# A change to a kernel

A Trainium2 kernel in raw Bass. Each change is traced through the code before it is run; then its result is given, and at the end why.

## The kernel

This version passes the check below. Parts that the changes do not touch are left out, as marked.

~~~python
from contextlib import ExitStack
import concourse.bass as bass
from concourse import mybir
ALU = mybir.AluOpType
ACT = mybir.ActivationFunctionType
AX = mybir.AxisListType.X
F32 = mybir.dt.float32
F32R = mybir.dt.float32r
BF16 = mybir.dt.bfloat16
I32 = mybir.dt.int32
P = 128
def macaron_kernel(nc, x_in, W_qkv, b_qkv, W_o, b_o, gate_w, w_up, w_down, expert_bias,
                   Wq, Wk, Wv, f_gate, f_up, f_down, out, stages=("moe0", "attn0", "moe1", "ffn0", "attn1", "ffn1")):
    NB, S, D = x_in.shape
    TPB = S // P
    NPAIR = NB // 2
    NE, HID, _ = w_up.shape
    CPE = HID // P
    CH = NE * CPE
    NPR = b_qkv.shape[0] // 3 // P
    DH = P // 2
    HD = NPR * P
    F = f_gate.shape[0]
    FT = -(-F // P)
# ... lines 25 to 31 left out
    with ctx:
        def sb(name, shape, dt=F32):
            return ctx.enter_context(nc.sbuf_tensor(name, shape, dt))
        def psum(name, shape, dt=F32):
# ... lines 36 to 38 left out
        def sems(prefix, names):
            return {n: sem(f"{prefix}_{n}") for n in names.split()}
        bank = [psum(f"bank{i}", [P, 512]) for i in range(8)]
        x = sb("x_res", [P, NB * TPB, D])
        ident = sb("ident", [P, P])
        ident_bf = sb("ident_bf", [P, P], BF16)
        upT_hi = sb("upT_hi", [P, CH, P], F32R)
        upT_lo = sb("upT_lo", [P, CH, P], F32R)
        downT = sb("downT", [P, CH, D])
        gateT_hi = sb("gateT_hi", [P, NE], F32R)
        gateT_lo = sb("gateT_lo", [P, NE], F32R)
        ebias = sb("ebias", [P, NE])
        tri = sb("tri", [P, NE, NE])
        pick = sb("pick", [3 * NE, NE, P], BF16)
# ... lines 53 to 55 left out
        bqk = sb("bqk", [P, NPR, 3])
        bv = sb("bv", [P, HD])
        woT = sb("woT", [P, NPR, D])
        bo = sb("bo", [P, 1])
        fgT = sb("fgT", [P, F])
        fuT = sb("fuT", [P, F])
        fdT = sb("fdT", [P, FT, D])
# ... lines 63 to 72 left out
        stage = carve((2 * CH + 1 + 3 * NPR + NPR) * P).rearrange("p (t d) -> p t d", d=P)
        fstage = carve(3 * FT * P)
        fs_v, fs_e = carve(3 * FT * P), carve(3 * FT * P)
# ... lines 76 to 79 left out
        f_x, f_xv, f_xe = carve(S), carve(S), carve(S)
        f_sg = [carve(F) for _ in range(2)]
        f_h = [carve(F) for _ in range(2)]
        f_v = [carve(F) for _ in range(2)]
        f_e = [carve(F) for _ in range(2)]
        f_q = [carve(FT * P) for _ in range(2)]
        f_xT = [carve(S), sb("f_xT1", [P, S])[:, :]]
        f_qT = [carve(FT * P).rearrange("p (c t) -> p c t", c=FT) for _ in range(2)]
        a_q = [carve(S) for _ in range(2)]
        a_k = [carve(S) for _ in range(2)]
        a_v = [carve(S).rearrange("p (t d) -> p t d", d=D) for _ in range(2)]
        a_p = [carve(S) for _ in range(2)]
        a_pT = [carve(S).rearrange("p (t d) -> p t d", d=D) for _ in range(2)]
        a_y = [carve(S) for _ in range(2)]
        NBK = 3 * FT * P // BLK
        bmax = [sb(f"bmax{i}", [P, NBK]) for i in range(2)]
        bscale = [sb(f"bscale{i}", [P, NBK]) for i in range(2)]
        bnudged = [sb(f"bnudged{i}", [P, NBK]) for i in range(2)]
        binv = [sb(f"binv{i}", [P, NBK]) for i in range(2)]
        xmax = sb("xmax", [P, S // BLK])
        xscale = sb("xscale", [P, S // BLK])
        xnudged = sb("xnudged", [P, S // BLK])
        xinv = sb("xinv", [P, S // BLK])
# ... lines 103 to 106 left out
        q_hi = [sb(f"q_hi{i}", [P, S], F32R) for i in range(2)]
        q_lo = [sb(f"q_lo{i}", [P, S], F32R) for i in range(2)]
        k_hi = [sb(f"k_hi{i}", [P, S], F32R) for i in range(2)]
        k_lo = [sb(f"k_lo{i}", [P, S], F32R) for i in range(2)]
# ... lines 111 to 114 left out
        zT = [sb(f"zT{i}", [P, S]) for i in range(2)]
# ... lines 116 to 120 left out
        yT_hi = [sb(f"yT_hi{i}", [P, S], F32R) for i in range(2)]
        yT_lo = [sb(f"yT_lo{i}", [P, S], F32R) for i in range(2)]
        exp_l = sb("exp_l", [P, TPB, NE])
        den = sb("den", [P, TPB, NE])
        score = sb("score", [P, TPB, NE])
        biased = sb("biased", [P, TPB, NE])
        beats = sb("beats", [P, TPB, NE, NE])
        ties = sb("ties", [P, TPB, NE, NE])
        rank = sb("rank", [P, TPB, NE])
        wsel = sb("wsel", [P, TPB, NE])
        wrest = sb("wrest", [P, TPB, NE])
        w3 = sb("w3", [P, TPB, 3, NE], BF16)
        w3T = [sb(f"w3T{i}", [3 * NE, S], BF16) for i in range(2)]
        wb = [sb(f"wb{i}", [P, S]) for i in range(2)]
# ... lines 135 to 143 stand in the diff
            "moe": "stat dch pch rstd yn yT hi lo logit expl pden srec pool redu rank w3 w3Tp w3T u t h d bc wb acc oT outT",
            "attn0": "dch stat pch rstd yn yT hi lo vp misc pq pk hiq hik loq lok s max exp inv vs z zc o oT outT",
            "ffn": "dch stat pch rstd yn yT xq xT g sg u hc0 hc1 hq hT hTc o acc pad",
            "attn1": "dch stat pch rstd yn yT yc pq qc pk kc pv vc s m max exp inv pt ptc o acc",
        }
        M = {}
        own = {}
        for name in stages:
            kind = name if name in kinds else name[:-1]
            if kind not in own:
                own[kind] = [sems(kind, kinds[kind]), 0]
# ... lines 155 to 179 stand in the diff
            blocks = y.shape[1] // BLK
            yb, vb, eb, qb = (t.rearrange("p (b k) -> p b k", k=BLK) for t in (y, val, exp, q))
            wide = [P, blocks, BLK]
            over = lambda t: t[:, 0:blocks].rearrange("p (b a) -> p b a", a=1).broadcast_to(wide)
            MAGIC = 1.5 * 2.0 ** 22
            return [
                lambda: vec.tensor_reduce(mx[:, 0:blocks], yb, AX, ALU.max, apply_absolute_value=True),
                lambda: vec.tensor_scalar(sc[:, 0:blocks], mx[:, 0:blocks], 1.0 / 6.0, 1e-12, ALU.mult, ALU.max),
                lambda: vec.tensor_scalar(nud[:, 0:blocks], sc[:, 0:blocks], 1.0 + 2.0 ** -21, None, ALU.mult),
                lambda: vec.reciprocal(inv[:, 0:blocks], nud[:, 0:blocks]),
                lambda: pool.tensor_tensor(vb, yb, over(inv), ALU.mult),
                lambda: vec.tensor_scalar(exp.bitcast(I32), val.bitcast(I32), 0x7F800000, None, ALU.bitwise_and),
                lambda: vec.tensor_scalar(exp, exp, 1.0, None, ALU.max),
                lambda: vec.scalar_tensor_tensor(val, exp, MAGIC, val, ALU.mult, ALU.add),
                lambda: vec.scalar_tensor_tensor(val, exp, -MAGIC, val, ALU.mult, ALU.add),
                lambda: pool.tensor_tensor(qb, vb, over(sc), ALU.mult),
# ... lines 196 to 218 stand in the diff
            for w, src in enumerate((Wq, Wk, Wv)):
                sp.dma_start(wqk1[:, w, :], src).then_inc(load["w1"], 16)
        def setup_gpsimd(pool):
            pool.memset(ident[:, :], 0.0).then_inc(setup["id_zero"], 1)
            pool.memset(tri[:, :, :], 1.0).then_inc(setup["id_zero"], 1)
            pool.memset(pick[:, :, :], 0.0).then_inc(setup["id_zero"], 1)
            pool.memset(mask_kq[:, :], 0.0).then_inc(setup["id_zero"], 1)
            pool.memset(mask_qk[:, :], 0.0).then_inc(setup["id_zero"], 1)
            pool.memset(minus_half[:, :], -0.5).then_inc(setup["consts"], 1)
            pool.wait_ge(setup["id_zero"], 5)
            pool.affine_select(out=ident[:, :], in_=ident[:, :], compare_op=ALU.not_equal, fill=1.0,
                               base=0, pattern=[[-1, P]], channel_multiplier=1).then_inc(setup["id"], 1)
            pool.affine_select(out=tri[:, :, :], in_=tri[:, :, :], compare_op=ALU.is_gt, fill=0.0,
                               base=0, pattern=[[1, NE], [-1, NE]], channel_multiplier=0).then_inc(setup["tri"], 1)
            pool.affine_select(out=mask_kq[:, :], in_=mask_kq[:, :], compare_op=ALU.is_ge, fill=NEG,
                               base=0, pattern=[[1, P]], channel_multiplier=-1).then_inc(setup["mask"], 1)
            pool.affine_select(out=mask_qk[:, :], in_=mask_qk[:, :], compare_op=ALU.is_ge, fill=NEG,
                               base=0, pattern=[[-1, P]], channel_multiplier=1).then_inc(setup["mask"], 1)
            for k in range(3):
                if k:
                    pool.wait_ge(setup["pick"], k)
                pool.affine_select(out=pick[:, :, :], in_=pick[:, :, :], compare_op=ALU.not_equal, fill=1.0,
# ... lines 241 to 310 stand in the diff
            for t in range(TPB):
                dve.wait_ge(s["dch"], T.of(links, n, t + 1))
                if t == 0:
                    dve.wait_ge(s["rstd"], T.of(1, n))
# ... lines 315 to 317 left out
        def ln_norm(dve, s, T, n):
            dve.wait_ge(s["rstd"], T.of(1, n + 1))
            dve.wait_ge(s["yT"], T.of(1, n))
            for t in range(TPB):
                nc.vector.tensor_scalar(yn[:, t, :], x[:, T.tile(n, t), :], mv[:, t, 0:1], rstd[:, t:t + 1],
                                        ALU.subtract, ALU.mult).then_inc(s["yn"], 1)
        def ln_rstd(pool, s, T, n, rms=False):
            links = 6 if rms else 1
            k = 0
            def link(ins):
                nonlocal k
                k += 1
                ins.then_inc(s["pch"], 1)
# ... lines 331 to 345 left out
        G = 2 * CH
# ... lines 347 to 359 left out
        def moe_vector(dve, name):
            s, base = M[name]
            LINKS = 8
            def prep_lo(T, n):
                dve.wait_ge(s["hi"], T.at(2, n + 1))
                nc.vector.tensor_tensor(yT_lo[n % 2][:, :], bank[7][:, :], yT_hi[n % 2][:, :].bitcast(F32),
                                        ALU.subtract).then_inc(s["lo"], 1)
            def prep_sigmoid(T, n):
# ... lines 368 to 370 left out
            def prep_rank(T, n):
                dve.wait_ge(s["pool"], T.at(2, n + 1))
                base = n * LINKS + TPB
                bi = biased[:, :, :].rearrange("p t (a e) -> p t a e", a=1).broadcast_to([P, TPB, NE, NE])
                bj = biased[:, :, :].rearrange("p t (e a) -> p t e a", a=1).broadcast_to([P, TPB, NE, NE])
                tr = tri[:, :, :].rearrange("p (a j) i -> p a j i", a=1).broadcast_to([P, TPB, NE, NE])
# ... lines 377 to 379 left out
                nc.vector.tensor_tensor(ties[:, :, :, :], ties[:, :, :, :], tr, ALU.mult).then_inc(s["dch"], 1)
# ... lines 381 to 385 left out
            def chunk(T, g):
                dve.wait_ge(s["u"], T.at(G, g + 1))
                dve.wait_ge(s["wb"], T.at(2 * NE, g // CPE + 1))
                dve.wait_ge(s["h"], T.at(G, max(0, g - 2)))
# ... lines 390 to 397 left out
            def body(T, last):
                for g in range(G):
                    for n, o in ((1, 0), (2, CH)):
# ... lines 401 to 406 left out
                        if g == o + 6:
                            prep_lo(T, n)
                        if g == o + 9:
                            prep_sigmoid(T, n)
# ... lines 411 to 424 stand in the diff
        def moe_gpsimd(pool, name):
            s, base = M[name]
            STEPS = 6
            def prep(T, n):
                k = 0
                def link(ins):
                    nonlocal k
                    k += 1
                    ins.then_inc(s["w3"], 1)
# ... lines 434 to 441 left out
                eb = ebias[:, :].rearrange("p (a e) -> p a e", a=1).broadcast_to([P, TPB, NE])
# ... lines 443 to 450 left out
                link(nc.gpsimd.tensor_tensor(wrest[:, :, :], wsel[:, :, :], w3[:, :, 0, :], ALU.subtract))
                alone(pool)
                link(nc.gpsimd.tensor_copy(w3[:, :, 1, :], wrest[:, :, :]))
                link(nc.gpsimd.tensor_tensor(wsel[:, :, :], wrest[:, :, :], w3[:, :, 1, :], ALU.subtract))
                alone(pool)
                nc.gpsimd.tensor_copy(w3[:, :, 2, :], wsel[:, :, :]).then_inc(s["rank"], 1)
                assert k == STEPS
            def body(T, last):
# ... lines 459 to 465 stand in the diff
            s, base = M[name]
            def prep_hi(T, n):
                act.wait_ge(s["yT"], T.at(2, n + 1))
                act.wait_ge(s["u"], T.at(G, max(0, (n - 1) * CH)))
                nc.scalar.activation(yT_hi[n % 2][:, :], bank[7][:, :], ACT.Copy).then_inc(s["hi"], 1)
            def prep_exp(T, n):
                act.wait_ge(s["logit"], T.at(2, n + 1))
                act.wait_ge(s["pden"], T.at(2, n))
                nc.scalar.activation(exp_l[:, :, :], bank[7][:, 0:TPB * NE], ACT.Exp, scale=-1.0).then_inc(s["expl"], 1)
            def prep_w3T(T, n):
                act.wait_ge(s["w3Tp"], T.at(2, n + 1))
                act.wait_ge(s["bc"], T.at(2 * NE, max(0, (n - 1) * NE)))
                nc.scalar.activation(w3T[n % 2][:, :], bank[7][0:3 * NE, 0:S // 2].bitcast(BF16), ACT.Copy).then_inc(s["w3T"], 1)
            def bcast(T, e):
                act.wait_ge(s["bc"], T.at(2 * NE, e + 1))
                act.wait_ge(s["t"], T.at(G, max(0, CPE * (e - 1))))
                nc.scalar.activation(wb[e % 2][:, :], bank[5][:, :], ACT.Copy).then_inc(s["wb"], 1)
            def square(T, g):
                act.wait_ge(s["t"], T.at(G, g + 1))
                act.wait_ge(s["d"], T.at(G, max(0, g - 2)))
                nc.scalar.activation(hbuf[g % 3][:, :], tbuf[g % 3][:, :], ACT.Square).then_inc(s["h"], 1)
            def evac(T, n):
                act.wait_ge(s["d"], T.at(G, (n + 1) * CH))
                act.wait_ge(s["outT"], T.at(2, n))
                nc.scalar.activation(oT[:, :], bank[3 + n][:, :], ACT.Copy, scale=0.5).then_inc(s["oT"], 1)
            def body(T, last):
                bcast(T, 0)
                for g in range(G):
                    for n, o in ((1, 0), (2, CH)):
                        if n == 2 and last:
                            continue
                        if g == o + 5:
                            prep_hi(T, n)
                        if g == o + 8:
                            prep_exp(T, n)
                        if g == o + 13:
                            prep_w3T(T, n)
                    if g % CPE == CPE - 1 and g + 1 < G:
                        bcast(T, (g + 1) // CPE)
# ... lines 505 to 513 stand in the diff
            s, base = M[name]
            def prep_transpose(T, n):
                pe.wait_ge(s["yn"], T.at(2 * TPB, (n + 1) * TPB))
                pe.wait_ge(s["w3T"], T.at(2, n))
                for t in range(TPB):
                    last = nc.tensor.transpose(bank[7][:, t * P:(t + 1) * P], yn[:, t, :], ident[:, :])
                last.then_inc(s["yT"], 1)
            def prep_logits(T, n):
                pe.wait_ge(s["lo"], T.at(2, n + 1))
                for t in range(TPB):
                    o = bank[7][:, t * NE:(t + 1) * NE]
                    ts = slice(t * P, (t + 1) * P)
                    nc.tensor.matmul(o, yT_hi[n % 2][:, ts], gateT_hi[:, :], start=True, stop=False)
                    nc.tensor.matmul(o, yT_hi[n % 2][:, ts], gateT_lo[:, :], start=False, stop=False)
                    last = nc.tensor.matmul(o, yT_lo[n % 2][:, ts], gateT_hi[:, :], start=False, stop=True)
                last.then_inc(s["logit"], 1)
            def prep_w3(T, n):
                pe.wait_ge(s["rank"], T.at(2, n + 1))
                pe.wait_ge(s["expl"], T.at(2, n + 1))
                dst = bank[7][0:3 * NE, 0:S // 2].bitcast(BF16)
                for t in range(TPB):
                    last = nc.tensor.transpose(dst[:, t * P:(t + 1) * P], w3[:, t, :, :].rearrange("p a e -> p (a e)"),
                                               ident_bf[:, :])
                last.then_inc(s["w3Tp"], 1)
            def bcast(T, e):
                if e % NE == 0:
                    pe.wait_ge(s["w3T"], T.at(2, e // NE + 1))
                pe.wait_ge(s["wb"], T.at(2 * NE, e))
                nc.tensor.matmul(bank[5][:, :], pick[:, e % NE, :], w3T[e // NE % 2][:, :], start=True, stop=True)\
                    .then_inc(s["bc"], 1)
            def up(T, g):
                n, c = g // CH, g % CH
                if c == 0:
                    pe.wait_ge(s["lo"], T.at(2, n + 1))
                pe.wait_ge(s["t"], T.at(G, max(0, g - 2)))
                o = bank[g % 3][:, :]
                nc.tensor.matmul(o, upT_hi[:, c, :], yT_hi[n][:, :], start=True, stop=False)
                nc.tensor.matmul(o, upT_hi[:, c, :], yT_lo[n][:, :], start=False, stop=False)
                nc.tensor.matmul(o, upT_lo[:, c, :], yT_hi[n][:, :], start=False, stop=True).then_inc(s["u"], 1)
            def down(T, g):
                n, c = g // CH, g % CH
                pe.wait_ge(s["h"], T.at(G, g + 1))
                if c == 0:
                    pe.wait_ge(s["oT"], T.at(2, 0))
                nc.tensor.matmul(bank[3 + n][:, :], downT[:, c, :], hbuf[g % 3][:, :], start=c == 0, stop=c == CH - 1)\
                    .then_inc(s["d"], 1)
            def out_transpose(T, n):
                pe.wait_ge(s["oT"], T.at(2, n + 1))
                pe.wait_ge(s["acc"], T.at(2, n))
                for t in range(TPB):
                    last = nc.tensor.transpose(bank[6][:, t * P:(t + 1) * P], oT[:, t * P:(t + 1) * P], ident[:, :])
                last.then_inc(s["outT"], 1)
            def body(T, last):
                bcast(T, 0)
                for g in range(G):
                    for n, o in ((1, 0), (2, CH)):
                        if n == 2 and last:
                            continue
                        if g == o + 4:
                            prep_transpose(T, n)
                        if g == o + 7:
                            prep_logits(T, n)
                        if g == o + 12:
                            prep_w3(T, n)
                    up(T, g)
                    if g % CPE == CPE - 1 and g + 1 < G:
                        bcast(T, (g + 1) // CPE)
                    if g >= 2:
# ... lines 582 to 593 stand in the diff
            body(Turn(0, batches, base), True, False)
            with eng.Fori(1, n - 1) as i:
                body(Turn(i, batches, base), False, False)
            body(Turn(n - 1, batches, base), False, True)
        def active(jj, count, first, last):
            return (jj >= 0 or not first) and jj < count
        def before(k, first):
            return max(0, k) if first else k
        G0 = 2 * NPR
# ... lines 603 to 606 left out
        def attn0_tensor(pe):
            s = M["attn0"]
            def transposes(T, n, use):
                pe.wait_ge(s["yn"], T.of(TPB, n + 1))
                pe.wait_ge(s["misc"], use)
                for t in range(TPB):
                    last = nc.tensor.transpose(bank[7][:, t * P:(t + 1) * P], yn[:, t, :], ident[:, :])
                last.then_inc(s["yT"], 1)
            def v_group(T, n, j, use):
                t, half = j % TPB, j // TPB
                if j == 0:
                    pe.wait_ge(s["lo"], T.of(1, n + 1))
                pe.wait_ge(s["misc"], use)
                ts, hs = slice(t * P, (t + 1) * P), slice(half * S, (half + 1) * S)
# ... lines 621 to 624 left out
            def project(T, g, c):
                n, p = g // NPR, g % NPR
                if p == 0 and c == 0:
                    pe.wait_ge(s["lo"], T.of(1, n + 1))
                pe.wait_ge(s["lok" if c else "loq"], T.at(G0, g))
                ws = slice(p * P, (p + 1) * P)
# ... lines 631 to 635 left out
            def scores(T, g, m, first):
# ... lines 637 to 642 left out
                rows, ks, qs = slice(h * DH, (h + 1) * DH), slice(kt * P, (kt + 1) * P), slice(kt * P, S)
                o = bank[c % 3][:, 0:S - kt * P]
                kh, kl, qh, ql = (t[g % 2][rows, u] for t, u in ((k_hi, ks), (k_lo, ks), (q_hi, qs), (q_lo, qs)))
# ... lines 646 to 649 left out
            def attend(T, g, kt):
# ... lines 651 to 654 left out
                for h in range(2):
                    last = nc.tensor.matmul(bank[5][h * DH:(h + 1) * DH, kt * P:S], vscaled[g % 2][:, 2 * kt + h, :],
# ... lines 657 to 659 left out
            def output(T, g):
                p = g % NPR
                pe.wait_ge(s["zc"], T.at(G0, g + 1))
                if p == 0:
                    pe.wait_ge(s["oT"], T.at(2, g // NPR))
                nc.tensor.matmul(bank[6][:, :], woT[:, p, :], zT[g % 2][:, :], start=p == 0, stop=p == NPR - 1)\
                    .then_inc(s["o"], 1)
            def out_transpose(T, n, use, split):
                pe.wait_ge(s["oT"], T.at(2, n + 1))
                pe.wait_ge(s["misc"], use)
                pe.wait_ge(s["lo"], T.at(2, split))
                for t in range(TPB):
                    last = nc.tensor.transpose(bank[7][:, t * P:(t + 1) * P], oT[:, t * P:(t + 1) * P], ident[:, :])
                last.then_inc(s["outT"], 1)
            def body(T, first, last_turn):
# ... lines 675 to 679 left out
                for g in range(G0):
                    for m in range(T0):
# ... lines 682 to 686 left out
                        if m == 1 and g == NPR + 1 and not last_turn:
                            transposes(T, 2, misc(0))
                        if m == 1 and g == NPR + 2:
# ... lines 690 to 698 left out
                        if m in (3, 6) and NPR + 3 <= g < NPR + 3 + VG // 2 and not last_turn:
                            v_group(T, 2, 2 * (g - NPR - 3) + m // 6, misc())
                        if m >= T0 - TPB and (g >= 1 or not first):
                            attend(T, g - 1, m - (T0 - TPB))
                if last_turn:
                    output(T, G0 - 2)
                    for kt in range(TPB):
                        attend(T, G0 - 1, kt)
                    output(T, G0 - 1)
# ... lines 708 to 713 stand in the diff
            project(Turn(0), 0, 0)
            project(Turn(0), 0, 1)
            steps(pe, 2, body)
        def attn0_vector(dve):
            s = M["attn0"]
            def split_y(T, n):
                dve.wait_ge(s["hi"], T.of(1, n + 1))
                nc.vector.tensor_tensor(yT_lo[n % 2][:, :], bank[7][:, :], yT_hi[n % 2][:, :].bitcast(F32), ALU.subtract)\
                    .then_inc(s["lo"], 1)
            def v_bias(T, n, j):
                t, half = j % TPB, j // TPB
                dve.wait_ge(s["vp"], T.of(VG, n, j + 1))
                if j == 0:
                    dve.wait_ge(s["vs"], T.at(G0, max(0, (n - 1) * NPR)))
                nc.vector.tensor_tensor(v[n % 2][:, t, half * S:(half + 1) * S], bank[7][:, :],
                                        bv[:, half * S:(half + 1) * S], ALU.add).then_inc(s["misc"], 1)
            def split(T, g, c):
                dve.wait_ge(s["hik" if c else "hiq"], T.at(G0, g + 1))
                hi, lo = (k_hi, k_lo) if c else (q_hi, q_lo)
                nc.vector.scalar_tensor_tensor(lo[g % 2][:, :], bank[3 + c][:, :], bqk[:, g % NPR, c:c + 1],
                                               hi[g % 2][:, :].bitcast(F32), ALU.add, ALU.subtract)\
                    .then_inc(s["lok" if c else "loq"], 1)
            def tile_max(T, g, m):
                c = T0 * g + m
                dve.wait_ge(s["s"], T.at(T0 * G0, c + 1))
                nc.vector.tensor_reduce(nmax[g % 2][:, m:m + 1], bank[c % 3][:, 0:S - m // 2 * P], AX, ALU.max, negate=True)\
# ... lines 740 to 748 left out
            def body(T, first, last_turn):
                for g in range(G0):
                    for m in range(T0):
                        tile_max(T, g, m)
                        if m == 1:
# ... lines 754 to 757 left out
                            if g == NPR and not last_turn:
# ... lines 759 to 761 left out
                        if m == 5 and g == NPR and not last_turn:
# ... lines 763 to 765 left out
                        if m == 3 and g == NPR + 1 and not last_turn:
                            split_y(T, 2)
                        if m == 3 and g == NPR + 2:
# ... lines 769 to 771 left out
                        if m == 3 and (g + 1 < G0 or not last_turn):
                            split(T, g + 1, 0)
                        if m == 5 and (g + 1 < G0 or not last_turn):
                            split(T, g + 1, 1)
                        if m in (4, 7) and 3 <= g < 3 + VG // 2:
                            v_bias(T, 1, 2 * (g - 3) + m // 7)
                        if m in (4, 7) and NPR + 3 <= g < NPR + 3 + VG // 2 and not last_turn:
                            v_bias(T, 2, 2 * (g - NPR - 3) + m // 7)
                if last_turn:
                    inverse(T, G0 - 1)
                    add_out(T, 1)
# ... lines 783 to 788 stand in the diff
            split(Turn(0), 0, 0)
            split(Turn(0), 0, 1)
            steps(dve, 2, body)
            dve.wait_ge(s["misc"], NB * (1 + VG))
            nc.vector.engine_nop().then_inc(done["attn0"], 1)
        def attn0_scalar(act):
            s = M["attn0"]
            def round_y(T, n):
                act.wait_ge(s["yT"], T.of(1, n + 1))
                act.wait_ge(s["pk"], T.at(G0, max(0, (n - 1) * NPR)))
                nc.scalar.activation(yT_hi[n % 2][:, :], bank[7][:, :], ACT.Copy).then_inc(s["hi"], 1)
            def rounded(T, g, c):
                act.wait_ge(s["pk" if c else "pq"], T.at(G0, g + 1))
                hi = k_hi if c else q_hi
                nc.scalar.activation(hi[g % 2][:, :], bank[3 + c][:, :], ACT.Identity, bias=bqk[:, g % NPR, c:c + 1])\
                    .then_inc(s["hik" if c else "hiq"], 1)
            def exponent(T, g, m, first):
# ... lines 806 to 809 left out
                nc.scalar.activation(prob[g % 2][:, h, ROWS[kt]:ROWS[kt + 1]], bank[c % 3][:, 0:S - kt * P], ACT.Exp,
                                     bias=nmax[g % 2][:, m:m + 1], accum_out=sums[g % 2][:, m:m + 1]).then_inc(s["exp"], 1)
            def copy_z(T, g, first):
                act.wait_ge(s["z"], T.at(G0, g + 1))
                act.wait_ge(s["o"], T.at(G0, before(g - 1, first)))
                nc.scalar.activation(zT[g % 2][:, :], bank[5][:, :], ACT.Copy).then_inc(s["zc"], 1)
            def evac(T, n):
                act.wait_ge(s["o"], T.at(G0, (n + 1) * NPR))
                act.wait_ge(s["outT"], T.at(2, n))
                nc.scalar.activation(oT[:, :], bank[6][:, :], ACT.Identity, bias=bo[:, :]).then_inc(s["oT"], 1)
            def body(T, first, last_turn):
                for g in range(G0):
                    for m in range(T0):
# ... lines 823 to 827 left out
                        if m == 2 and g == NPR + 1 and not last_turn:
# ... lines 829 to 833 left out
                        if m == 5 and g == NPR + 1:
# ... lines 835 to 841 left out
            act.wait_ge(after("attn0"), 1)
# ... lines 843 to 845 left out
            steps(act, 2, body)
        def attn0_gpsimd(pool):
            s = M["attn0"]
            def scale_v(T, g, first):
                pool.wait_ge(s["inv"], T.at(G0, g + 1))
                if g % NPR == 0:
                    pool.wait_ge(s["misc"], T.at(MISC, 2 * VG if g else VG if first else VG - 1))
                vp = v[g // NPR][:, :, g % NPR * P:(g % NPR + 1) * P].rearrange("p t (h d) -> p t h d", d=DH)
                ri = rinv[g % 2][:, :].rearrange("p (t h a) -> p t h a", h=2, a=1).broadcast_to([P, TPB, 2, DH])
# ... lines 855 to 865 left out
            pool.wait_ge(after("attn0"), 1)
# ... lines 867 to 883 left out
        def ffn_vector(dve, name):
            s, base = M[name]
            def x_step(T, n, k):
                if k:
                    dve.wait_ge(s["xq"], T.of(QSTEPS, n, k))
# ... lines 889 to 926 left out
            dve.wait_ge(after(name), 1)
            for b in range(2):
                nc.vector.memset(f_q[b][:, F:FT * P], 0.0).then_inc(s["pad"], 1)
# ... lines 930 to 936 left out
            nc.vector.engine_nop().then_inc(done[name], 1)
        def ffn_gpsimd(pool, name):
            s, base = M[name]
            def x_part(T, n, k):
                pool.wait_ge(s["xq"], T.of(QSTEPS, n, k))
# ... lines 942 to 961 left out
            pool.wait_ge(after(name), 1)
# ... lines 963 to 967 left out
        def ffn_scalar(act, name):
            s, base = M[name]
            def copy_x(T, n):
                act.wait_ge(s["yT"], T.of(1, n + 1))
                act.wait_ge(s["u"], T.at(JF, max(0, (n - 1) * TPB)))
                nc.scalar.activation(f_xT[n % 2], bank[7][:, :], ACT.Copy).then_inc(s["xT"], 1)
            def silu(T, j, first):
# ... lines 975 to 977 left out
                nc.scalar.activation(f_sg[j % 2], bank[j % 2][:, 0:F], ACT.Silu).then_inc(s["sg"], 1)
# ... lines 979 to 994 left out
            act.wait_ge(after(name), 1)
            copy_x(Turn(0, 2, base), 0)
            steps(act, 2, body, base)
        def ffn_tensor(pe, name):
            s, base = M[name]
            def transpose_x(T, n):
                pe.wait_ge(s["xq"], T.of(QSTEPS, n + 1))
# ... lines 1002 to 1005 left out
            def gate_up(T, j, first):
# ... lines 1007 to 1009 left out
                xt = f_xT[j // TPB][:, j % TPB * P:(j % TPB + 1) * P]
                if j >= 2 or not first:
                    pe.wait_ge(s["sg"], T.at(JF, j - 1))
                nc.tensor.matmul(bank[b][:, 0:F], xt, fgT[:, :], start=True, stop=True).then_inc(s["g"], 1)
                if j >= 2 or not first:
                    pe.wait_ge(s[f"hc{b}"], chain_at(T, j - 2, 1))
                nc.tensor.matmul(bank[2 + b][:, 0:F], xt, fuT[:, :], start=True, stop=True).then_inc(s["u"], 1)
# ... lines 1017 to 1022 left out
            def down(T, j, first):
# ... lines 1024 to 1042 left out
            pe.wait_ge(after(name), 1)
            pe.wait_ge(s["pad"], 2 * (base // NPAIR + 1))
# ... lines 1045 to 1047 left out
        def attn1_tensor(pe):
# ... lines 1049 to 1113 left out
            pe.wait_ge(after("attn1"), 1)
# ... lines 1115 to 1119 left out
        def attn1_vector(dve):
# ... lines 1121 to 1158 left out
            dve.wait_ge(after("attn1"), 1)
# ... lines 1160 to 1163 left out
            steps(dve, 2, body)
            dve.wait_ge(s["acc"], NB * TPB)
            nc.vector.engine_nop().then_inc(done["attn1"], 1)
        def attn1_scalar(act):
            s = M["attn1"]
            def copy_y(T, n):
                act.wait_ge(s["yT"], T.of(1, n + 1))
                nc.scalar.activation(a_y[n % 2], bank[7][:, :], ACT.Copy).then_inc(s["yc"], 1)
            def copy_q(T, n):
                act.wait_ge(s["pq"], T.of(1, n + 1))
                nc.scalar.activation(a_q[n % 2], bank[5][:, :], ACT.Copy).then_inc(s["qc"], 1)
            def exponent(T, j, first):
# ... lines 1176 to 1181 left out
                nc.scalar.activation(a_p[b][:, 0:w], bank[b][:, 0:w], ACT.Exp, scale=SCALE, bias=a_max[b][:, 1:2],
                                     accum_out=a_sum[b][:, :]).then_inc(s["exp"], 1)
            def copy_p(T, j, first):
# ... lines 1185 to 1188 left out
                nc.scalar.activation(a_pT[j % 2][:, 0:w, :], bank[2 + j % 2][:, 0:w * P].rearrange("p (t d) -> p t d", d=P),
                                     ACT.Copy).then_inc(s["ptc"], 1)
# ... lines 1191 to 1202 left out
            act.wait_ge(after("attn1"), 1)
            copy_y(Turn(0), 0)
            copy_q(Turn(0), 0)
            steps(act, 2, body)
        def attn1_gpsimd(pool):
# ... lines 1208 to 1211 left out
                    ln_rstd(pool, s, T, 2)
            pool.wait_ge(after("attn1"), 1)
            ln_rstd(pool, s, Turn(0), 0)
            steps(pool, 2, body)
        block = ctx.enter_context(nc.Block())
# ... lines 1217 to 1223 stand in the diff
        @block.gpsimd
        def _(pool):
            setup_gpsimd(pool)
            for name in stages:
                if name.startswith("moe"):
                    moe_gpsimd(pool, name)
                if name == "attn0":
                    attn0_gpsimd(pool)
                if name.startswith("ffn"):
                    ffn_gpsimd(pool, name)
                if name == "attn1":
# ... lines 1235 to 1241 stand in the diff
                if name == "attn0":
                    attn0_scalar(act)
                if name.startswith("ffn"):
                    ffn_scalar(act, name)
                if name == "attn1":
# ... lines 1247 to 1253 stand in the diff
                if name == "attn0":
                    attn0_vector(dve)
                if name.startswith("ffn"):
                    ffn_vector(dve, name)
                if name == "attn1":
# ... lines 1259 to 1265 stand in the diff
                if name == "attn0":
                    attn0_tensor(pe)
                if name.startswith("ffn"):
                    ffn_tensor(pe, name)
                if name == "attn1":
# ... lines 1271 to 1275 left out
def kernel(**inputs):
# ... lines 1277 to 1282 left out
    for name in _INS:
        a = _np.ascontiguousarray(inputs[name])
        arrays[f"in_{name}_dram"] = a
        args.append(nc.dram_tensor(f"in_{name}_dram", a.shape, _mybir.dt.from_np(a.dtype), kind="ExternalInput").ap())
    for i, (shape, dtype) in enumerate(_OUTS):
        dt = _mybir.dt.from_np(_np.dtype(dtype))
        args.append(nc.dram_tensor(f"out_{i}_dram", shape, dt, kind="ExternalOutput").ap())
# ... lines 1290 to 1293 left out
~~~

## The check

Each version is built for the chip and then run in the instruction-level simulator with its race detector on. The run must end, and the outputs must be finite and agree with the reference within bounds. A version can fail by a data race, a semaphore race, a deadlock, NaN or inf, wrong values, a read of memory that it has not written, or a refusal by the build. The simulator fills memory that was never written with NaN and refuses most reads of bytes that still belong to an earlier tile. The race detector takes semaphore waits and drains, with what follows from them, as order. Queue order serves between TensorE's matmuls and transposes, except in the row-tile case below; on another engine it does not order a compute instruction's write after an earlier compute instruction's read, whatever the distance. It also counts as data races, when nothing orders them, two engines on one PSUM bank and 32-partition quadrant, reads included; two matmuls from different row tiles of one tiling mode into one bank and quadrant; and two Pool instructions in which different Q7 cores both read or both write the same 16 partitions, the cores being counted from each operand's start partition. A wait on an engine's compute instruction covers its earlier compute instructions. Most reads of SBUF or PSUM bytes last written under another tensor's name are refused, padding included.

## Change 1, to the kernel above

~~~diff
--- before.py
+++ after.py
@@ -135,9 +135,9 @@
         tbuf = [sb(f"tbuf{i}", [P, S]) for i in range(3)]
         hbuf = [sb(f"hbuf{i}", [P, S]) for i in range(3)]
         oT = sb("oT", [P, S])
-        load = sems("load", "x up down gate bias qkv wo f w1")
-        setup = sems("setup", "id_zero id consts tri pick mask tr hi done pad fq bv bvc")
-        done = sems("done", " ".join(["setup"] + list(stages)))
+        load = sems("load", "x0 x up down gate bias qkv wo f w1")
+        setup = sems("setup", "id_zero id consts tri pick mask tr hi lo pad fq bv bvc")
+        done = sems("done", " ".join(stages))
         stored = sem("stored")
         passed = sem("passed")
         kinds = {
@@ -155,25 +155,31 @@
             M[name] = own[kind][0] if name in kinds else tuple(own[kind])
             own[kind][1] += NPAIR
         def after(name):
-            i = stages.index(name)
-            return done[stages[i - 1]] if i else done["setup"]
+            return done[stages[stages.index(name) - 1]]
         def alone(eng):
             eng.sem_inc(passed, 1)
-        def setup_groups():
-            for g in range(CH // 4):
-                yield [stage[:, 4 * g + k, :] for k in range(4)], upT_hi[:, 4 * g:4 * g + 4, :], upT_lo[:, 4 * g:4 * g + 4, :], load["up"]
-            for g in range(CH // 4):
-                yield [stage[:, CH + 4 * g + k, :] for k in range(4)], downT[:, 4 * g:4 * g + 4, :], None, load["down"]
-            yield [stage[0:NE, 2 * CH, :]], gateT_hi[:, :], gateT_lo[:, :], load["gate"]
+        def weight_groups():
             flat_hi, flat_lo = (w[:, :, :].rearrange("p c n -> p (c n)") for w in (qkvT_hi, qkvT_lo))
-            for g in range(3 * NPR // 4):
-                cols = slice(g * S, (g + 1) * S)
-                yield [stage[:, Q0 + 4 * g + k, :] for k in range(4)], flat_hi[:, cols], flat_lo[:, cols], load["qkv"]
-            for g in range(NPR // 4):
-                yield [stage[:, O0 + 4 * g + k, :] for k in range(4)], woT[:, 4 * g:4 * g + 4, :], None, load["wo"]
-            for w, dst in enumerate((fgT[:, :], fuT[:, :])):
-                yield [fstage[0:min(P, F - t * P), (w * FT + t) * P:(w * FT + t + 1) * P] for t in range(FT)], dst, None, None
-            yield [fstage[:, (2 * FT + t) * P:(2 * FT + t + 1) * P] for t in range(FT)], fdT[:, :, :], None, None
+            router = [([stage[0:NE, 2 * CH, :]], gateT_hi[:, :], gateT_lo[:, :], load["gate"], 16)]
+            up = [([stage[:, 4 * g + k, :] for k in range(4)], upT_hi[:, 4 * g:4 * g + 4, :], upT_lo[:, 4 * g:4 * g + 4, :],
+                   load["up"], 16) for g in range(CH // 4)]
+            down = [([stage[:, CH + 4 * g + k, :] for k in range(4)], downT[:, 4 * g:4 * g + 4, :], None, load["down"], 16)
+                    for g in range(CH // 4)]
+            qkv = [([stage[:, Q0 + 4 * g + k, :] for k in range(4)], flat_hi[:, g * S:(g + 1) * S], flat_lo[:, g * S:(g + 1) * S],
+                    load["qkv"], 48) for g in range(3 * NPR // 4)]
+            wo = [([stage[:, O0 + 4 * g + k, :] for k in range(4)], woT[:, 4 * g:4 * g + 4, :], None, load["wo"], 16)
+                  for g in range(NPR // 4)]
+            fp4 = [([fstage[0:min(P, F - t * P), (w * FT + t) * P:(w * FT + t + 1) * P] for t in range(FT)], dst, None,
+                    setup["fq"], QSTEPS) for w, dst in enumerate((fgT[:, :], fuT[:, :]))]
+            fp4 += [([fstage[:, (2 * FT + t) * P:(2 * FT + t + 1) * P] for t in range(FT)], fdT[:, :, :], None,
+                     setup["fq"], QSTEPS)]
+            return router + up, down, qkv + wo, fp4
+        QSTEPS = 10
+        PARTS = [len(part) for part in ([0] * (1 + CH // 4), [0] * (CH // 4), [0] * NPR, [0] * 3)]
+        def numbered(part):
+            n0 = sum(PARTS[:part])
+            return [(n0 + i, bank[7] if part == 3 else bank[(n0 + i) % 4], group)
+                    for i, group in enumerate(weight_groups()[part])]
         Q0 = 2 * CH + 1
         O0 = Q0 + 3 * NPR
         def quant_steps(vec, pool, y, val, exp, q, mx, sc, nud, inv):
@@ -196,23 +202,23 @@
             ]
         def setup_sync(sp):
             xt = x_in.rearrange("b (t p) d -> p (b t) d", p=P)
-            sp.dma_start(x[:, 0:TPB, :], xt[:, 0:TPB, :]).then_inc(load["x"], 16)
+            sp.dma_start(x[:, 0:TPB, :], xt[:, 0:TPB, :]).then_inc(load["x0"], 16)
+            sp.dma_start(stage[0:NE, 2 * CH, :], gate_w).then_inc(load["gate"], 16)
             sp.dma_start(stage[:, 0:CH, :], w_up.rearrange("e (c p) d -> p (e c) d", p=P)).then_inc(load["up"], 16)
+            sp.dma_start(ebias[:, :], expert_bias.rearrange("(a e) -> a e", a=1).broadcast_to([P, NE])).then_inc(load["bias"], 16)
             sp.dma_start(stage[:, CH:2 * CH, :].rearrange("p (e c) h -> p e (c h)", c=CPE),
                          w_down.rearrange("e p h -> p e h")).then_inc(load["down"], 16)
-            sp.dma_start(stage[0:NE, 2 * CH, :], gate_w).then_inc(load["gate"], 16)
-            sp.dma_start(ebias[:, :], expert_bias.rearrange("(a e) -> a e", a=1).broadcast_to([P, NE])).then_inc(load["bias"], 16)
             wq = W_qkv.rearrange("(p r c) m -> c r p m", r=P, c=3)
             for c in range(3):
                 sp.dma_start(stage[:, Q0 + c * NPR:Q0 + (c + 1) * NPR, :], wq[c]).then_inc(load["qkv"], 16)
             sp.dma_start(stage[:, O0:O0 + NPR, :].rearrange("p t d -> p (t d)"), W_o).then_inc(load["wo"], 16)
+            sp.dma_start(x[:, TPB:, :], xt[:, TPB:, :]).then_inc(load["x"], 16)
             for w, src in enumerate((f_gate, f_up)):
                 for t in range(FT):
                     rows = min(P, F - t * P)
                     sp.dma_start(fstage[0:rows, (w * FT + t) * P:(w * FT + t + 1) * P], src[t * P:t * P + rows, :])\
                       .then_inc(load["f"], 16)
             sp.dma_start(fstage[:, 2 * FT * P:2 * FT * P + F], f_down).then_inc(load["f"], 16)
-            sp.dma_start(x[:, TPB:, :], xt[:, TPB:, :]).then_inc(load["x"], 16)
             with nc.allow_non_contiguous_dma("a few hundred biases"):
                 sp.dma_start(bqk[:, :, :], b_qkv.rearrange("(p r c) -> r p c", r=P, c=3)).then_inc(load["w1"], 16)
                 sp.dma_start(bo[:, :], b_o.rearrange("(d a) -> d a", a=1)).then_inc(load["w1"], 16)
@@ -241,70 +247,44 @@
                                    base=-k * NE, pattern=[[-1, NE], [0, P]], channel_multiplier=1).then_inc(setup["pick"], 1)
             pool.wait_ge(setup["id"], 1)
             pool.tensor_copy(ident_bf[:, :], ident[:, :]).then_inc(setup["id"], 1)
-        def setup_tensor(pe):
-            pe.wait_ge(setup["id"], 2)
-            for n, (tiles, hi, lo, loaded) in enumerate(setup_groups()):
-                if loaded is None:
-                    pe.wait_ge(setup["fq"], QSTEPS)
-                else:
-                    pe.wait_ge(loaded, 48 if loaded is load["qkv"] else 16)
-                if n >= 4:
-                    pe.wait_ge(setup["hi"], n - 3)
-                    pe.wait_ge(setup["done"], n - 3)
+        def weights_tensor(pe, part):
+            for n, b, (tiles, hi, lo, ready, count) in numbered(part):
+                pe.wait_ge(ready, count)
+                back = 1 if part == 3 else 4
+                if n >= back:
+                    pe.wait_ge(setup["hi"], n - back + 1)
+                    pe.wait_ge(setup["lo"], n - back + 1)
                 for k, tile in enumerate(tiles):
                     rows = tile.shape[0]
-                    last = nc.tensor.transpose(bank[n % 4][:, k * P:k * P + rows], tile, ident[0:rows, 0:rows])
+                    last = nc.tensor.transpose(b[:, k * P:k * P + rows], tile, ident[0:rows, 0:rows])
                 last.then_inc(setup["tr"], 1)
-            pe.wait_ge(load["w1"], 16 * 5)
-            for p in range(NPR):
-                last = nc.tensor.matmul(bank[4 + p // 4][:, p % 4 * P:(p % 4 + 1) * P], bqk[:, p, 2:3].broadcast_to([P, P]),
-                                        ident[:, :], start=p % 4 == 0, stop=p % 4 == 3, skip_group_check=True)
-            last.then_inc(setup["bv"], 1)
-        QSTEPS = 10
-        def setup_scalar(act):
-            for n, (tiles, hi, lo, loaded) in enumerate(setup_groups()):
+        def weights_scalar(act, part):
+            for n, b, (tiles, hi, lo, ready, count) in numbered(part):
                 act.wait_ge(setup["tr"], n + 1)
                 width = sum(t.shape[0] for t in tiles)
-                src = bank[n % 4][:, 0:width]
+                nc.scalar.activation(hi, b[:, 0:width], ACT.Copy).then_inc(setup["hi"], 1)
+        def weights_vector(dve, part):
+            for n, b, (tiles, hi, lo, ready, count) in numbered(part):
+                dve.wait_ge(setup["hi"], n + 1)
+                width = sum(t.shape[0] for t in tiles)
                 if lo is not None:
-                    nc.scalar.activation(hi, src, ACT.Copy).then_inc(setup["hi"], 1)
+                    ins = nc.vector.tensor_tensor(lo, b[:, 0:width], hi.bitcast(F32), ALU.subtract)
                 else:
-                    nc.scalar.activation(hi, src, ACT.Copy).then_inc(setup["hi"], 1)
-        def setup_vector(dve):
+                    ins = nc.vector.engine_nop()
+                ins.then_inc(setup["lo"], 1)
+        def pad_vector(dve):
             rest = F - (FT - 1) * P
             nc.vector.memset(fstage[rest:P, (FT - 1) * P:FT * P], 0.0).then_inc(setup["pad"], 1)
             nc.vector.memset(fstage[rest:P, (2 * FT - 1) * P:2 * FT * P], 0.0).then_inc(setup["pad"], 1)
             nc.vector.memset(fstage[:, 2 * FT * P + F:3 * FT * P], 0.0).then_inc(setup["pad"], 1)
-            dve.wait_ge(load["bias"], 16)
-            groups = list(setup_groups())
-            split = [n for n, g in enumerate(groups) if g[2] is not None]
-            for n, (tiles, hi, lo, loaded) in enumerate(groups):
-                if n == split[-1] + 1:
-                    dve.wait_ge(load["f"], 16 * (2 * FT + 1))
-                    dve.wait_ge(setup["pad"], 3)
-                    steps = quant_steps(nc.vector, nc.vector, fstage, fs_v, fs_e, fstage, bmax[0], bscale[0], bnudged[0], binv[0])
-                    assert len(steps) == QSTEPS
-                    for k, step in enumerate(steps):
-                        step().then_inc(setup["fq"], 1)
-                        dve.wait_ge(setup["fq"], k + 1)
-                dve.wait_ge(setup["hi"], n + 1)
-                width = sum(t.shape[0] for t in tiles)
-                if lo is not None:
-                    ins = nc.vector.tensor_tensor(lo, bank[n % 4][:, 0:width], hi.bitcast(F32), ALU.subtract)
-                else:
-                    ins = nc.vector.engine_nop()
-                ins.then_inc(setup["done"], 1)
-            dve.wait_ge(setup["bv"], 1)
-            for h in range(NPR // 4):
-                nc.vector.tensor_copy(bv[:, h * S:(h + 1) * S], bank[4 + h][:, :]).then_inc(setup["bvc"], 1)
-            dve.wait_ge(setup["bvc"], NPR // 4)
-            dve.wait_ge(setup["done"], n + 1)
-            dve.wait_ge(load["x"], 32)
-            dve.wait_ge(setup["tri"], 1)
-            dve.wait_ge(setup["mask"], 2)
-            dve.wait_ge(setup["pick"], 3)
-            dve.wait_ge(setup["consts"], 1)
-            nc.vector.engine_nop().then_inc(done["setup"], 1)
+        def quantise_vector(dve, k):
+            if k == 0:
+                dve.wait_ge(load["f"], 16 * (2 * FT + 1))
+                dve.wait_ge(setup["pad"], 3)
+            else:
+                dve.wait_ge(setup["fq"], k)
+            quant_steps(nc.vector, nc.vector, fstage, fs_v, fs_e, fstage, bmax[0], bscale[0], bnudged[0], binv[0])[k]()\
+                .then_inc(setup["fq"], 1)
         def ln_stats(dve, s, T, n, links):
             for t in range(TPB):
                 nc.vector.bn_stats(st6[:, t, :], x[:, T.tile(n, t), :]).then_inc(s["dch"], 1)
@@ -411,14 +391,27 @@
                         if g == o + 11:
                             prep_rank(T, n)
                     chunk(T, g)
+                    if name == stages[0] and last and 3 <= g < 3 + 2 * QSTEPS and g % 2:
+                        quantise_vector(dve, (g - 3) // 2)
                     if g == CH + 4:
                         add_out(T, 0)
+                if name == stages[0] and last:
+                    weights_vector(dve, 3)
                 add_out(T, 1)
-            dve.wait_ge(after(name), 1)
+            if name == stages[0]:
+                dve.wait_ge(load["x0"], 16)
+            else:
+                dve.wait_ge(after(name), 1)
             ln_stats(dve, s, Turn(0, 2, base), 0, LINKS)
             ln_norm(dve, s, Turn(0, 2, base), 0)
-            for step in (prep_lo, prep_sigmoid, prep_rank):
+            for part, step in enumerate((prep_lo, prep_sigmoid, prep_rank)):
+                if name == stages[0]:
+                    weights_vector(dve, part)
+                    if part == 2:
+                        dve.wait_ge(setup["tri"], 1)
                 step(Turn(0, 2, base), 0)
+            if name == stages[0]:
+                dve.wait_ge(load["x"], 16)
             turns(dve, body, base)
             dve.wait_ge(s["acc"], Turn(NPAIR, 2, base).of(1, 0))
             nc.vector.engine_nop().then_inc(done[name], 1)
@@ -459,7 +452,11 @@
                 prep(T, 1)
                 if not last:
                     prep(T, 2)
-            pool.wait_ge(after(name), 1)
+            if name == stages[0]:
+                pool.wait_ge(setup["consts"], 1)
+                pool.wait_ge(load["bias"], 16)
+            else:
+                pool.wait_ge(after(name), 1)
             prep(Turn(0, 2, base), 0)
             turns(pool, body, base)
         def moe_scalar(act, name):
@@ -505,9 +502,14 @@
                     square(T, g)
                     if g == CH + 2:
                         evac(T, 0)
+                    if name == stages[0] and last and g == G - 4:
+                        weights_scalar(act, 3)
                 evac(T, 1)
-            act.wait_ge(after(name), 1)
-            for step in (prep_hi, prep_exp, prep_w3T):
+            if name != stages[0]:
+                act.wait_ge(after(name), 1)
+            for part, step in enumerate((prep_hi, prep_exp, prep_w3T)):
+                if name == stages[0]:
+                    weights_scalar(act, part)
                 step(Turn(0, 2, base), 0)
             turns(act, body, base)
         def moe_tensor(pe, name):
@@ -582,12 +584,22 @@
                         down(T, g - 2)
                     if g == CH + 3:
                         out_transpose(T, 0)
+                    if name == stages[0] and last and g == G - 4:
+                        weights_tensor(pe, 3)
                 down(T, G - 2)
                 down(T, G - 1)
                 out_transpose(T, 1)
-            pe.wait_ge(after(name), 1)
-            for step in (prep_transpose, prep_logits, prep_w3):
+            if name == stages[0]:
+                pe.wait_ge(setup["id"], 2)
+            else:
+                pe.wait_ge(after(name), 1)
+            for part, step in enumerate((prep_transpose, prep_logits, prep_w3)):
+                if name == stages[0]:
+                    weights_tensor(pe, part)
                 step(Turn(0, 2, base), 0)
+            if name == stages[0]:
+                pe.wait_ge(setup["lo"], sum(PARTS[:3]))
+                pe.wait_ge(setup["pick"], 3)
             turns(pe, body, base)
         def steps(eng, batches, body, base=0):
             n = NB // batches
@@ -708,6 +720,13 @@
                     out_transpose(T, 1, misc(), 2)
                 assert use == MISC + 1 - VG if last_turn else use == MISC
             pe.wait_ge(after("attn0"), 1)
+            pe.wait_ge(load["w1"], 16 * 5)
+            for p in range(NPR):
+                last = nc.tensor.matmul(bank[p // 4][:, p % 4 * P:(p % 4 + 1) * P], bqk[:, p, 2:3].broadcast_to([P, P]),
+                                        ident[:, :], start=p % 4 == 0, stop=p % 4 == 3, skip_group_check=True)
+            last.then_inc(setup["bv"], 1)
+            pe.wait_ge(setup["mask"], 2)
+            pe.wait_ge(setup["bvc"], NPR // 4)
             transposes(Turn(0), 0, 0)
             for j in range(VG):
                 v_group(Turn(0), 0, j, j)
@@ -783,6 +802,10 @@
             dve.wait_ge(after("attn0"), 1)
             ln_stats(dve, s, Turn(0), 0, A_LINKS)
             ln_norm(dve, s, Turn(0), 0)
+            dve.wait_ge(setup["bv"], 1)
+            for h in range(NPR // 4):
+                nc.vector.tensor_copy(bv[:, h * S:(h + 1) * S], bank[h][:, :]).then_inc(setup["bvc"], 1)
+            dve.wait_ge(setup["bvc"], NPR // 4)
             split_y(Turn(0), 0)
             for j in range(VG):
                 v_bias(Turn(0), 0, j)
@@ -1217,7 +1240,7 @@
         @block.sync
         def _(sp):
             setup_sync(sp)
-            sp.wait_ge(done[stages[-1]] if stages else done["setup"], 1)
+            sp.wait_ge(done[stages[-1]], 1)
             ot = out.rearrange("b (t p) d -> p (b t) d", p=P)
             sp.dma_start(ot, x[:, :, :]).then_inc(stored, 16)
             sp.wait_ge(stored, 16)
@@ -1235,7 +1258,6 @@
                     attn1_gpsimd(pool)
         @block.scalar
         def _(act):
-            setup_scalar(act)
             for name in stages:
                 if name.startswith("moe"):
                     moe_scalar(act, name)
@@ -1247,7 +1269,7 @@
                     attn1_scalar(act)
         @block.vector
         def _(dve):
-            setup_vector(dve)
+            pad_vector(dve)
             for name in stages:
                 if name.startswith("moe"):
                     moe_vector(dve, name)
@@ -1259,7 +1281,6 @@
                     attn1_vector(dve)
         @block.tensor
         def _(pe):
-            setup_tensor(pe)
             for name in stages:
                 if name.startswith("moe"):
                     moe_tensor(pe, name)
~~~

### Trace

1. Hunks, in order.
   - Semaphores: `load` gains `x0`; `setup` swaps `done` for `lo`; `done["setup"]` goes.
   - `weight_groups()` has four parts, with `PARTS` as `[1 + CH//4, CH//4, NPR, 3]`. `numbered` gives banks `n % 4`, or `bank[7]` for part 3.
   - DMA order changes, with x split over `x0` and `x`.
   - `setup_tensor/scalar/vector` become `weights_*(eng, part)`, `pad_vector` and `quantise_vector`.
   - In the first moe stage, parts 0 to 2 are placed between the prep steps. Part 3 and the quantise steps are placed in the last turn's body.
   - attn0 takes the bv matmuls (banks `p // 4`), the bv copies, and the waits on `w1`, `mask` and `bvc`.
   - The sync wait and the calls at block heads change.

2. Does x arrive before it is read? Vector waits `load["x0"]` at 16 before `ln_stats(..., 0, ...)`, which reads tiles of batch 0, and `load["x"]` at 16 before `turns`. Each semaphore counts one DMA. All later x reads by Vector follow those waits. This closes.

3. Constants. `ident` and `ident_bf`: PE waits `setup["id"]` at 2, the copy's increment. `tri`: Vector waits 1 before `prep_rank`. `pick`: PE waits 3 before `turns`, whose first act is `bcast`. `ebias` and `minus_half`: Pool waits `load["bias"]` and `consts` before `prep`. Masks: PE waits 2 in attn0. Each has its line.

4. Parts 0 to 2 on PE. With CH = 16 and NPR = 8 as sample sizes (the dimensions are not printed), n runs 0..4, 5..8, 9..16, in banks 0,1,2,3,0, then 1,2,3,0, and so on. Group 4 reuses bank 0 and waits `hi` >= 1 and `lo` >= 1. Scalar gives `hi` after `tr`; Vector gives `lo` after `hi`, so both reads of group 0 are over. Group 16 waits 13 and 13. This closes for PSUM.

5. Can the prologue lock up? Vector runs pads, stats, `ln_norm` (needing Pool's `rstd`, which needs Vector's stats, not PE), part 0, `prep_lo`, part 1, `prep_sigmoid`, part 2, `prep_rank`. PE runs part 0, `prep_transpose`, part 1, `prep_logits`, part 2, `prep_w3`; Scalar runs part 0, `prep_hi`, part 1, `prep_exp`, part 2, `prep_w3T`. The orders agree stage by stage. PE at group 4 wants `lo` >= 1, which Vector gives after `ln_norm`, with no PE result needed but `tr`. No cycle appears here.

6. Is gateT ready for `prep_logits`? Group 0 is the gate. The wait `lo` >= 1 at group 4, before `prep_transpose`, covers both halves. The up weights are read after `pe.wait_ge(setup["lo"], sum(PARTS[:3]))`, 17 in the sample. For down and wo groups Vector's `engine_nop` follows its wait on `hi`, so Scalar's copy is covered. Banks 0 to 2 are free for `up` by the same wait.

7. Quantise steps in the last turn. `3 <= g < 23 and g % 2` gives g = 3, 5, ..., 21, so k = 0..9, all ten with G = 32. Step 0 waits `load["f"]` and `pad` at 3; step k waits `fq` at k. After g = 21, `fq` reaches 10. PE wants `fq` >= 10 at g = G - 4 = 28, after `up` up to 28, while Vector's chunk 21 needs only `u` for g = 21. That wait can be met.

8. Part 3 on PE. In the body, after `up(T, g)` and `down(T, g - 2)` at g == G - 4, `weights_tensor(pe, 3)` runs. Here `back = 1`, with n = 17, 18, 19. For n = 17 the waits are `hi` >= 17 and `lo` >= 17, both already met by parts 0 to 2. PE transposes into `bank[7]` and increments `tr` to 18. For n = 18 they are `hi` >= 18 and `lo` >= 18.

9. Who supplies `hi` 18? Scalar runs `weights_scalar(act, 3)` at g == G - 4, after `square(T, 28)`, which waits `t` at 29. Vector's chunk 28 needs `u` >= 29 in the turn, which PE gave by `up(T, 28)` before part 3. So the first copy runs and `hi` reaches 18.

10. Who supplies `lo` 18? The only increments are in `weights_vector`. Its part 3 call stands under `if name == stages[0] and last:`, indented level with `for g in range(G)`, so it runs after the whole loop. The loop's chunks 29, 30 and 31 come first. `chunk` starts with `dve.wait_ge(s["u"], T.at(G, g + 1))`: chunk 29 needs the turn's 30th `u`.

11. Can PE give that `u`? `up(T, 29)` is issued in the next trip of PE's loop, behind the remaining groups of part 3. PE stands at `pe.wait_ge(setup["lo"], 18)`. At that point the turn's `u` count is 29, that is g = 0..28. Vector stands at chunk 29 wanting 30. Vector cannot reach `weights_vector(dve, 3)`, and PE cannot leave the wait. Scalar is waiting for `tr` 19 in group 18, and cannot help.

12. Does the cycle depend on the sample sizes? In general the second group of part 3 waits `lo` >= n0 + 1 with n0 = `sum(PARTS[:3])`, and parts 0 to 2 give exactly n0. PE has `u` at G - 3 in the turn, and Vector needs G. `PARTS[3]` is 3, so a second group always exists. The cycle stands for every timing, and for every size at which the `fq` wait at g = G - 4 can be met.

13. Remaining places, briefly. `bank[7]` at part 3: the last turn does no n = 2 prep, and PE's bcast for the second batch waited `w3T`, behind the earlier bank 7 readers. In attn0 the bv matmuls write banks 0 and 1 after `done["moe0"]`, Vector copies after `bv`, and PE waits `bvc` before transposes and scores. `w1` at 80 matches five DMAs. No race appears ahead of the blocked point.

14. Forecast: the prologue and earlier turns run in order, then the last turn of moe0 stops for ever, PE on `setup["lo"]` and Vector on `s["u"]`. No data race or unwritten read was found before it, and the hang is certain on every schedule.

Verdict before the run: it deadlocks (chance of passing: 3 in 100).

### Result

The version deadlocked.

~~~text
DeadlockException: Deadlock detected!
simulate(): machine quiescent with 13 timeline(s) still parked — deadlock:
  Core 0: PE waits for DVE, DVE waits for PE.
  The program has branches, so an instruction said to be still to come may never run.
  Core 0: PE is stuck at I-11018 (Matmult, kernel.py:259): setup_lo (Sem118) is 17 and must be >= 18. DVE I-5132 (ISA, kernel.py:273) would add 1, but comes 6 instructions after I-5121, where DVE is stuck; 2 more instructions would add to it.
  Core 0: DVE is stuck at I-5121 (EventSemaphore, just before kernel.py:370): moe_u (Sem149) is 125 and must be >= 126. PE I-11030 (Matmult, kernel.py:554) would add 1, but comes 9 instructions after I-11018, where PE is stuck; 66 more instructions would add to it.
  Core 0: PL is stuck at I-294 (EventSemaphore, just before kernel.py:316): done_moe0 (Sem123) is 0 and must be >= 1. DVE I-5140 (ISA, kernel.py:417) would add 1, but comes 10 instructions after I-5121, where DVE is stuck.
  Core 0: SP is stuck at I-75 (DMACopy, kernel.py:1245): done_ff
~~~

## Trying a fix

Steps 10 and 11 found it: PE waits for `setup_lo` 18 against 17, DVE for `moe_u` 126 against 125. The repair must place Vector's part 3 between chunks G - 4 and G - 3, matching PE and Scalar; chunk 28 has already run. The printed message is cut at `done_ff`.

~~~diff
--- before.py
+++ after.py
@@ -396,6 +396,6 @@
                     if g == CH + 4:
                         add_out(T, 0)
-                if name == stages[0] and last:
-                    weights_vector(dve, 3)
+                    if name == stages[0] and last and g == G - 4:
+                        weights_vector(dve, 3)
                 add_out(T, 1)
             if name == stages[0]:
~~~

After chunk 28, Vector answers each `hi` of part 3 with a `lo`, so PE passes 18 and 19 and reaches `up(T, 29)`. Scalar enters part 3 after square 28, which needs only the finished chunk. `fq` is 10 by g = 21, and `done["moe0"]` still follows all three copies. The counts do not change. What remains is a fault in attn0 or later that the hang hid, perhaps in a left-out line; passing is likely. Chance of passing: 88 in 100.

The patched version passed the check.

The run confirms that Vector's part 3 after chunk 28 ends the hang; the patched version was not run on a chip. This cures the fault and keeps the change. Vector now waits for Scalar's three copies between chunks 28 and 29. PE's kept `lo` wait in part 3 guards no read. By the printed code, dropping it there alone would end this cycle too, so "The repair must place" is too strict. "needs only the finished chunk" is false: `square` also waits for `s["d"]`, which `down(T, 25)` satisfies.

## Why change 1 failed

The rule is from the code: a queue stopped at a wait cannot issue what stands behind it. Before the change, `setup_tensor` and `setup_vector` went through all groups in one order ahead of every stage, so no `setup["done"]` increment stood behind a wait for stage work. A chip would hang too, since the cycle consists of real semaphore waits; not run there.

The trace in hindsight. The trace's forecast was right. Steps 8 to 11 decided it, step 10 by placing `weights_vector(dve, 3)` after the loop. The message's `setup_lo` count agrees with the sample total for parts 0 to 2, and step 12 shows that the cycle does not need those sizes. Step 7's "needs only `u`" leaves out that `chunk` also waits for `s["wb"]` and `s["h"]`; its conclusion stands. Step 3's words on the masks rest partly on left-out lines; the pass of the patched version supports them in the simulator only.

To carry over. When one-off work is inserted into the loops of several engines, compare the trip at which each engine enters it, and check that the increment a wait needs does not stand behind a wait for the blocked engine's later trips. Also ask whether the awaited instruction protects any access at all.
